# A change to a kernel

A Trainium2 kernel in raw Bass. Each change is traced through the code before it is run; then its result is given, and at the end why.

## The inputs

From the reference program:

~~~python
kernel_name = 'mk_xattn_ffn_d2_seqx_r4_2a03cb'
~~~

The reference program's inputs, by name, type and shape:

~~~text
x: float32 [4, 512, 512]
ctx_2048: float32 [4, 1024, 512]
mask_BxS2_bk0: bool [4, 1024]
L0_xattn_decay: float32 []
L0_xattn_W_in: float32 [512, 512]
L0_xattn_b_in: float32 [512]
L0_xattn_W_out: float32 [512, 512]
L0_xattn_b_out: float32 [512]
L0_xattn_gamma: float32 [512]
L0_xattn_beta: float32 [512]
L0_ffn_SU_ug: float32 [512]
L0_ffn_SU_dp: float32 [2048]
L0_ffn_Wscale_ug: float32 [4096]
L0_ffn_Wscale_dp: float32 [512]
L0_ffn_W_up: float32 [2048, 512]
L0_ffn_W_gate: float32 [2048, 512]
L0_ffn_W_down: float32 [512, 2048]
L1_ffn_gate_kernel: float32 [512, 32]
L1_ffn_gate_proj: float32 [32, 512, 192]
L1_ffn_up_proj: float32 [32, 512, 192]
L1_ffn_down_proj: float32 [32, 192, 512]
~~~

## The kernel

This version passes the check below. Parts that the changes do not touch are left out, as marked.

~~~python
from contextlib import ExitStack
import numpy as np
import concourse.bass as bass
from concourse import mybir
F32 = mybir.dt.float32
F16 = mybir.dt.float16
U8 = mybir.dt.uint8
I32 = mybir.dt.int32
ALU = mybir.AluOpType
ACT = mybir.ActivationFunctionType
AXX = mybir.AxisListType.X
P = 128
B, S, D, T2 = 4, 512, 512, 1024
KC = D // P
TT = S // P
NT = B * TT
INTER = 2048
FC = INTER // P
NE, M, TOPK = 32, 192, 8
# ... lines 20 to 25 left out
NTOK = B * S
NTILE = NTOK * TOPK // P + NE
TABLE = NTILE + 8
LIST = NTOK // P
TW = D + NE
U = 8
AHEAD = U // 2
V = 4
NEWTON = 13
MAGIC = 0x5F3759DF
KEYC = T2 // P
# ... lines 37 to 39 left out
N_S = 32.0
H_S = 64.0
C_S = 64.0
P_S = 1024.0
E_S = 64.0
C_BIN, C_SUG, C_SDP, C_WU, C_WG, C_DEC = 0, KC, 2 * KC, 2 * KC + FC, 2 * KC + 2 * FC, 2 * KC + 3 * FC
# ... lines 46 to 51 stand in the diff
    at = 3 * slot + place
# ... lines 53 to 65 stand in the diff
    return None, None, None
def wait(eng, sem, value):
    if isinstance(value, int) and value <= 0:
        return
    eng.wait_ge(sem, value)
# ... lines 71 to 73 left out
def build(nc, a_x, a_ctxT, a_ctx, a_mask, a_winT, a_woutT, a_cols, a_rows, a_wug, a_wdT,
          a_gk, a_exp, a_ident, a_had, a_tri, d_exp, d_list, d_tok, a_out):
    ctx = ExitStack()
    with ctx:
        def sb(name, shape, dt):
            return ctx.enter_context(nc.sbuf_tensor(name, shape, dt))
        def sem(name):
            return ctx.enter_context(nc.semaphore(name))
        X = sb("X", [P, NT * D], F32)
        HT = sb("HT", [P, 8192], F32)
        Z = sb("Z", [P, TT, D], F32)
        SUMM = sb("SUMM", [P, B, D], F32)
        ROWS = sb("ROWS", [P, 4, D], F32)
        COLS = sb("COLS", [P, NCOL], F32)
        BIG = sb("BIG", [P, 24576], F32)
        EX = sb("EX", [P, 3072], F32)
        ident = sb("ident", [P, P], F32)
        had = sb("had", [P, 2, P], F16)
        st = sb("st", [P, TT, 6], F32)
        mv = sb("mv", [P, TT, 2], F32)
        sm = sb("sm", [P, 16], F32)
        SG = sb("SG", [P, 2, FC], F32)
        cm = sb("cm", [P, KC, B], F32)
        sT = sb("sT", [P, KC, B], F32)
        valid = sb("valid", [P, B], F32)
        attn = sb("attn", [P, 2, 6], F32)
        nw = sb("nw", [P, 4, TT], F32)
        gk = sb("gk", [P, KC, NE], F32)
        gkh = sb("gkh", [P, KC, NE], F16)
        gkl = sb("gkl", [P, KC, NE], F16)
        tri = sb("tri", [P, 4, P], F16)
        RT = sb("RT", [P, 4, TT, NE], F32)
        G = sb("G", [P, 2, TT, NE], F32)
        SEL = sb("SEL", [P, TT, NE], F16)
        SELS = sb("SELS", [P, NE], F16)
        M8 = sb("M8", [P, TT, 8], F32)
        RS = sb("RS", [P, 2, TT], F32)
        RI = sb("RI", [P, 3, TT * NE], I32)
        RP = sb("RP", [P, TT * NE], F32)
        EOFF = sb("EOFF", [P, TT, NE], F32)
# ... lines 114 to 119 stand in the diff
            v = t[:, start:start + n].bitcast(F16)
            if len(shape) == 2:
                return v.rearrange("p (a b) -> p a b", a=shape[0])
            return v
        def f32(t, start, shape):
            v = t[:, start:start + int(np.prod(shape))]
            if len(shape) == 2:
                return v.rearrange("p (a b) -> p a b", a=shape[0])
            return v
        cxT = [f32(BIG, i * 4096, (KC, T2)) for i in range(B)]
        winT = f32(BIG, 16384, (KC, D))
        woutT = f32(BIG, 18432, (KC, D))
        vrow = BIG[:, 20480:20480 + T2]
        ones = BIG[:, 21504:21504 + T2]
        junk = BIG[:, 22528:22528 + T2]
        ssum = EX[0:B, 2048:2048 + D]
        WA = [f32(X, TT * D, (FC, P)), f32(X, 2 * TT * D, (FC, P)), f32(HT, 2048, (FC, P))]
        WB = f32(X, 3 * TT * D, (FC, P))
        Sh = f16(EX, 0, (FC, P))
        Sl = f16(EX, 1024, (FC, P))
        wug = f16(BIG, 0, (FC // 2, 2 * KC * 512))
        wst = [f32(HT, 4096, (KC, 512)), f32(HT, 6144, (KC, 512))]
        wst += [f32(BIG, 8192 + i * 2048, (KC, 512)) for i in range(4)] + wst
        w2h = f16(BIG, 16384, (FC, D))
        w2l = f16(BIG, 20480, (FC, D))
# ... lines 145 to 149 left out
        Z16 = Z[:, :, :].bitcast(F16)
        uh = [Z16[:, :, k * 2 * P:k * 2 * P + P] for k in range(KC)]
        ul = [Z16[:, :, k * 2 * P + P:(k + 1) * 2 * P] for k in range(KC)]
        gs = [EX[:, i * 512:(i + 1) * 512] for i in range(2)]
        af = [EX[:, 1024 + i * 512:1536 + i * 512] for i in range(2)]
        ah = [f16(EX, 2048 + i * 256, (512,)) for i in range(2)]
        al = [f16(EX, 2560 + i * 256, (512,)) for i in range(2)]
        cTst = f32(HT, 4096, (KC, T2))
        cTh = [f16(BIG, i * 8192, (KC, T2)) for i in range(2)]
        cTl = [f16(BIG, i * 8192 + 2048, (KC, T2)) for i in range(2)]
        cNh = [f16(BIG, i * 8192 + 4096, (KEYC, D)) for i in range(2)]
# ... lines 161 to 167 stand in the diff
        pTl = f16(EX, 2560, (KEYC, P))
        spare_rows = BIG[:, 23552:23552 + NE * LIST].bitcast(I32)
        est = [HT[:, 4096 + i * EH:4096 + (i + 1) * EH] for i in range(2)]
# ... lines 171 to 174 left out
        we = f16(BIG, 0, (2 * E16,))
        o = E16
        xg = [BIG[:, o + i * TW:o + (i + 1) * TW] for i in range(U)]
        o += U * TW
        yt = [BIG[:, o + i * D:o + (i + 1) * D] for i in range(V)]
        o += V * D
        xh = [f16(BIG, o + i * D // 2, (KC, P)) for i in range(2)]
        xl = [f16(BIG, o + D + i * D // 2, (KC, P)) for i in range(2)]
        o += 2 * D
        eg = [BIG[:, o + i * M:o + (i + 1) * M] for i in range(2)]
        o += 2 * M
        ea = [BIG[:, o + i * 2 * P:o + (i + 1) * 2 * P] for i in range(2)]
        o += 4 * P
        eah = [f16(BIG, o + i * P, (2 * P,)) for i in range(2)]
        eal = [f16(BIG, o + (2 + i) * P, (2 * P,)) for i in range(2)]
        zrow = BIG[:, o + 4 * P:o + 4 * P + TW]
        o = [0]
        def ex(n, dt=F32, p=P):
            v = EX[0:p, o[0]:o[0] + n]
# ... lines 194 to 200 stand in the diff
        CH = ex(1, F16)
        TWK = ex(4 * TABLE, p=1).rearrange("p (a t) -> p a t", a=4)
        TAB = ex(5 * TABLE, I32, p=1).rearrange("p (a t) -> p a t", a=5)
        TCUM = ex(NE, I32, p=1)
        GIX = ex(U, I32)
        def xt(tile):
            return X[:, bass.ds(tile * D, D)]
        s_const, s_rows, s_wio, s_x, s_gk, s_mask, s_out = (sem(n) for n in (
# ... lines 209 to 212 left out
        s_cT, s_cN = sem("keys_landed"), sem("values_landed")
        s_est = [sem(f"expert_half_landed{i}") for i in range(2)]
        s_eh, s_el, s_el2, s_eo = sem("expert_half_hi"), sem("expert_half_lo"), sem("expert_rows_lo"), sem("expert_half_stored")
# ... lines 216 to 223 left out
        s_tr, s_thi, s_tlo, s_hd = (sem(n) for n in (
            "transposed", "transposed_hi", "transposed_lo", "hadamard_done"))
        s_g, s_u, s_silu, s_a, s_ah, s_al, s_dn, s_x2 = (sem(n) for n in (
# ... lines 227 to 230 left out
        s_bias, s_val = sem("bias_ready"), sem("valid_ready")
        s_cth, s_ctl, s_cnh, s_cnl = (sem(n) for n in ("keys_hi", "keys_lo", "values_hi", "values_lo"))
        s_sc, s_s, s_mx, s_nm, s_p, s_pt, s_pth, s_ptl, s_rc, s_rv, s_rd, s_xr = (sem(n) for n in (
# ... lines 234 to 236 left out
        s_gkh, s_gkl, s_rc0 = sem("router_hi"), sem("router_lo"), sem("router_consts")
        s_lg, s_L, s_m8, s_mr, s_sel, s_dif, s_rex, s_gx, s_gs, s_grc, s_G = (sem(n) for n in (
            "logits_product", "logits_ready", "top8_ready", "top8_replaced", "selection_ready", "logits_minus_max",
            "router_exp", "selected_exp", "selected_sum", "selected_inverse", "routing_weights_ready"))
# ... lines 241 to 244 left out
        s_lst, s_zst, s_gst, s_res, s_zr, s_spare, s_idx = (sem(n) for n in (
# ... lines 246 to 251 left out
        s_add = [sem(f"tile_added{i}") for i in range(V)]
# ... lines 253 to 257 left out
        def _(sp):
            sp.dma_start(COLS[:, :], a_cols).then_inc(s_const, 16)
            for b in range(B):
                sp.dma_start(cxT[b], a_ctxT[b].rearrange("(k p) t -> p k t", p=P)).then_inc(s_cx[b], 16)
            sp.dma_start(winT, a_winT.rearrange("(k p) e -> p k e", p=P)).then_inc(s_wio, 16)
            sp.dma_start(woutT, a_woutT.rearrange("(k p) e -> p k e", p=P)).then_inc(s_wio, 16)
            def load_x(first, last):
                sp.dma_start(X[:, first * D:last * D].rearrange("p (t d) -> p t d", d=D),
                             a_x[first * P:last * P, :].rearrange("(t p) d -> p t d", p=P)).then_inc(s_x, 16)
            load_x(0, TT)
            sp.dma_start(ROWS[:, :, :], a_rows).then_inc(s_rows, 16)
# ... lines 269 to 271 left out
            sp.wait_ge(s_rc0, 1)
# ... lines 273 to 284 left out
            def store_half(e, h):
                dst = d_exp[bass.ds(e, 1), :, :].rearrange("a p w -> p (a w)")
                nl = (EH, EL - EH)[h]
                sp.dma_start(dst[:, h * EH:(h + 1) * EH], eoh).then_inc(s_eo, 16)
                sp.dma_start(dst[:, EW + h * EH:EW + h * EH + nl], eol[:, 0:nl]).then_inc(s_eo, 16)
# ... lines 290 to 293 left out
            load_x(TT, NT)
            with sp.Fori(0, NE - 1) as e:
                for h in range(2):
# ... lines 297 to 308 stand in the diff
                    sp.wait_ge(s_cnl, b)
                sp.dma_start(cNst, a_ctx[b].rearrange("(c p) d -> p c d", p=P)).then_inc(s_cN, 16)
            def store_routed(b):
                rows = d_tok[b * S:(b + 1) * S, :].rearrange("(t p) w -> p t w", p=P)
                sp.wait_ge(s_h, TT * (R_ROUND[b] + 1))
# ... lines 314 to 324 stand in the diff
            load_values(2)
            store_routed(0)
            load_keys(3)
            load_values(3)
            store_routed(1)
            store_routed(2)
            for b in range(B):
                sp.wait_ge(s_xr, TT * (b + 1))
# ... lines 333 to 335 left out
            def load_expert(e, h):
                src = d_exp[bass.ds(e, 1), :, :].rearrange("a p w -> p (a w)")
                sp.dma_start(we[:, h * E16:(h + 1) * E16], src).then_inc(s_wl, 16)
# ... lines 339 to 345 stand in the diff
                sp.wait_ge(s_ids[i], B // 2 * 16 * TT * TOPK)
            sp.dma_start(IDX[:, 0:NE * LIST], d_list.rearrange("(p c) a -> p (c a)", p=P)).then_inc(s_idx, 16)
            sp.wait_ge(s_tab, 1)
# ... lines 349 to 354 left out
            for w in range(V):
                sp.wait_ge(s_add[w], 16 + 16 * (NTILE // V))
        @block.gpsimd
        def _(pool):
            pool.iota(spare_rows, pattern=[[0, NE * LIST]], base=NTOK, channel_multiplier=1).then_inc(s_rc0, 1)
            pool.iota(IDS[:, :], pattern=[[P, NT]], base=0, channel_multiplier=1).then_inc(s_rc0, 1)
# ... lines 361 to 366 stand in the diff
            def load_slice(s):
                pool.dma_start(WA[s % 3], a_wdT[:, s * P:(s + 1) * P].rearrange("(c p) d -> p c d", p=P))\
                    .then_inc(s_wd[s % 3], 16)
# ... lines 370 to 372 left out
            for s in range(4):
                pool.wait_ge(s_wd[s % 3], 16 * (s // 3 + 1))
                src, dst = WA[s % 3], WB
                for n, h in enumerate((1, 2)):
                    i = src.rearrange("p (g t h) d -> p g t (h d)", t=2, h=h)
                    q = dst.rearrange("p (g t h) d -> p g t (h d)", t=2, h=h)
                    if s or n:
                        pool.wait_ge(s_fly, 4 * s + 2 * n)
                    pool.tensor_tensor(q[:, :, 0, :], i[:, :, 0, :], i[:, :, 1, :], ALU.add).then_inc(s_fly, 1)
                    pool.tensor_tensor(q[:, :, 1, :], i[:, :, 0, :], i[:, :, 1, :], ALU.subtract).then_inc(s_fly, 1)
                    src, dst = dst, src
# ... lines 384 to 387 left out
            with pool.Fori(0, B // 2) as it:
# ... lines 389 to 392 left out
                            pool.indirect_dma_start(d_list, bass.IndirectOffsetOnAxis(ap=POS[:, j, t, c:c + 1], axis=0),
                                                    IDC[:, j, t:t + 1], None).then_inc(s_ids[j], 16)
# ... lines 395 to 413 stand in the diff
                    pool.wait_ge(s_add[u % V], n * 16 + 16)
                pool.tensor_copy(GIX[:, u:u + 1], IDX[:, bass.ds(col, 1)]).then_inc(s_gi, 1)
                wait_apart(pool, s_gi, t + 1, s_ppassed)
                pool.indirect_dma_start(xg[u], None, d_tok, bass.IndirectOffsetOnAxis(ap=GIX[:, u:u + 1], axis=0))\
                    .then_inc(s_xg[u], 16)
            def add(t, u):
                first = pool.value_load(TAB[0:1, 4, bass.ds(t, 1)], min_val=0, max_val=NTILE - 1)
                for w in range(V):
                    pool.wait_ge(s_add[w], ((first + (V - 1 - w)) // V) * 16 + 16)
                wait_apart(pool, s_y, t + 1, s_ppassed)
                pool.indirect_dma_start(a_out, bass.IndirectOffsetOnAxis(ap=GIX[:, u:u + 1], axis=0), yt[u % V], None,
                                        compute_op=ALU.add).then_inc(s_add[u % V], 16)
            for t in range(AHEAD):
                gather(t, t, None)
            for u in range(U):
                gather(u + AHEAD, (u + AHEAD) % U, 1 if u + AHEAD >= U else None)
                add(u, u)
            with pool.Fori(1, NTILE // U) as it:
                for u in range(U):
                    t = it * U + u
                    gather(t + AHEAD, (u + AHEAD) % U, it * (U // V) + (u + AHEAD - U) // V + 1)
                    add(t, u)
        @block.scalar
        def _(act):
            act.wait_ge(s_const, 16)
            act.activation(sm[:, 0:1], COLS[:, C_DEC:C_DEC + 1], ACT.Sigmoid).then_inc(s_dec, 1)
            def fold_split_hi(s):
                act.wait_ge(s_fly, 4 * (s + 1))
                wait(act, s_w2p, 4 * s)
                act.activation(Sh, WA[s % 3], ACT.Copy, scale=W_S).then_inc(s_sh, 1)
            def fold_hi(s):
                act.wait_ge(s_w2p, 4 * s + 4)
                act.activation(w2h[:, :, s * P:(s + 1) * P], PS[:, 4:8, :].rearrange("p g (c n) -> p (g c) n", n=P), ACT.Copy,
                               scale=1.0 / N_S).then_inc(s_w2h, 1)
            def ffn_weights_hi(first, last):
                for c in range(first, last):
# ... lines 450 to 452 left out
                    act.activation(wug[:, c, 0:KC * 512], wst[c].rearrange("p k f -> p (k f)"), ACT.Copy, scale=W_S)\
                        .then_inc(s_wuh, 1)
            def transposed_hi(count, dst, bank, scale):
                act.wait_ge(s_tr, count)
# ... lines 457 to 459 left out
                act.activation(dst, src, ACT.Copy, scale=scale).then_inc(s_thi, 1)
            def chunk_hi(b, k):
                transposed_hi(b * 4 + (k + 1), uh[k], 2 + k % 2, COLS[:, C_SUG + k:C_SUG + k + 1])
            def hadamard_hi(b, j):
                act.wait_ge(s_hd, b * 4 + (j + 1))
                act.activation(had_hi(b, j), PS[:, 2 + j % 2, :], ACT.Copy).then_inc(s_thi, 1)
            def ffn_chunk(F, f, p):
                act.wait_ge(s_g, F + 1)
                act.activation(gs[p], PS[:, 0, :], ACT.Silu, scale=SG[:, 1, f]).then_inc(s_silu, 1)
                act.wait_ge(s_a, F + 1)
                act.activation(ah[p], af[p], ACT.Copy).then_inc(s_ah, 1)
            def split_half(e, h):
                act.wait_ge(s_est[h], e * 16 + 16)
                act.wait_ge(s_eo, e * 64 + (1 + 32 * h))
                act.activation(eoh, est[h], ACT.Copy, scale=E_S).then_inc(s_eh, 1)
# ... lines 475 to 499 left out
            def round_hi(q, k, dst, bank):
                transposed_hi(q * 4 + (k + 1), dst, bank, H_S)
# ... lines 502 to 514 left out
            def next_queries(f):
                if f in (9, 10):
                    for k in (2 * f - 18, 2 * f - 17):
                        round_hi(Q_ROUND[0], k, had_hi(0, k), 2 + k % 2)
            with act.Fori(0, B - 1) as b:
                ffn_chunks(b, 0, FC // 2)
                second_half(b, next_ffn(b + 1))
            ffn_chunks(B - 1, 0, FC // 2)
# ... lines 523 to 531 stand in the diff
                wait(act, s_pt, t)
                act.activation(pr, sc, ACT.Exp, bias=attn[:, t % 2, 1:2], accum_out=attn[:, t % 2, 2:3])\
                    .then_inc(s_p, 1)
            def router_exp(b):
                act.wait_ge(s_dif, b + 1)
                act.activation(RT[:, 3, :, :], RT[:, 2, :, :], ACT.Exp).then_inc(s_rex, 1)
            def side(b, slot, place):
                what, of, k = beside(b, slot, place)
                if what == "q":
                    round_hi(Q_ROUND[of], k, had_hi(of, k), 7)
                elif what == "r":
                    round_hi(R_ROUND[of], k, rh[:, k, :], 7)
            act.wait_ge(s_gk, 16)
            act.activation(gkh[:, :, :], gk[:, :, :], ACT.Copy, scale=E_S).then_inc(s_gkh, 1)
            act.wait_ge(s_dn, B * FC)
# ... lines 547 to 549 left out
            for b in range(B):
                for slot in range(TT):
                    t = b * TT + slot
                    act.wait_ge(s_pt, t + 1)
                    wait(act, s_rd, t)
# ... lines 555 to 569 stand in the diff
            router_exp(B - 1)
            def tile_hi(t, p):
                act.wait_ge(s_xt, t + 1)
                act.activation(xh[p], PS[:, p, :].rearrange("p (k n) -> p k n", n=P), ACT.Copy, scale=H_S).then_inc(s_xh, 1)
            def tile_silu(t, p):
                act.wait_ge(s_ug, t + 1)
                act.activation(eg[p], PS[:, 2 + p, 0:M], ACT.Silu, scale=1.0 / (H_S * E_S)).then_inc(s_es, 1)
            def hidden_hi(t, p):
                act.wait_ge(s_at, t + 1)
                act.activation(eah[p], PS[:, 4, 0:2 * P], ACT.Copy).then_inc(s_ah2, 1)
# ... lines 580 to 590 left out
        def _(dve):
# ... lines 592 to 600 left out
            v.tensor_tensor_scan(vrow, sm[:, 0:1].to_broadcast([P, T2]), ones, 0.0, ALU.mult, ALU.add)\
                .then_inc(s_pre, 1)
            dve.wait_ge(s_pre, 4)
            v.reduce_sum(sm[:, 1:2], vrow, AXX).then_inc(s_pre, 1)
            dve.wait_ge(s_pre, 5)
            v.tensor_scalar(sm[:, 2:2 + KC], COLS[:, C_BIN:C_BIN + KC], sm[:, 1:2], 1.0 / T2, ALU.mult, ALU.mult)\
                .then_inc(s_pre, 1)
            for b in range(B):
                dve.wait_ge(s_cx[b], 16)
                for k in range(KC):
                    if b or k:
                        dve.wait_ge(s_ttr, b * KC + k)
                    v.tensor_tensor_reduce(out=junk, in0=cxT[b][:, k, :], in1=vrow[:, ::-1], scale=1.0, scalar=0.0,
                                           op0=ALU.mult, op1=ALU.add, accum_out=cm[:, k, b:b + 1]).then_inc(s_ttr, 1)
            def fold_split_lo(s):
                dve.wait_ge(s_sh, s + 1)
                v.scalar_tensor_tensor(Sl, WA[s % 3], W_S, Sh, ALU.mult, ALU.subtract).then_inc(s_sl, 1)
            def fold_lo(s):
                dve.wait_ge(s_w2h, s + 1)
                v.scalar_tensor_tensor(w2l[:, :, s * P:(s + 1) * P], PS[:, 4:8, :].rearrange("p g (c n) -> p (g c) n", n=P),
                                       1.0 / N_S, w2h[:, :, s * P:(s + 1) * P], ALU.mult, ALU.subtract).then_inc(s_w2l, 1)
            def ffn_weights_lo(first, last):
                for c in range(first, last):
                    dve.wait_ge(s_wuh, c + 1)
                    v.scalar_tensor_tensor(wug[:, c, KC * 512:2 * KC * 512], wst[c].rearrange("p k f -> p (k f)"), W_S,
                                           wug[:, c, 0:KC * 512], ALU.mult, ALU.subtract).then_inc(s_wul, 1)
# ... lines 627 to 633 left out
            def inverse_root(m):
                steps = m * NEWTON
                var, half, y, work = (nw[:, i, :] for i in range(4))
                v.tensor_scalar(var, mv[:, :, 1], EPS, None, ALU.add).then_inc(s_nw, 1)
# ... lines 638 to 640 left out
                v.tensor_scalar(y.bitcast(I32), work.bitcast(I32), -1, MAGIC, ALU.mult, ALU.add).then_inc(s_nw, 1)
                v.tensor_scalar(half, var, -0.5, None, ALU.mult).then_inc(s_nw, 1)
                for i in range((NEWTON - 4) // 3):
                    dve.wait_ge(s_nw, steps + (4 + 3 * i))
                    v.tensor_tensor(work, y, half, ALU.mult).then_inc(s_nw, 1)
                    dve.wait_ge(s_nw, steps + (5 + 3 * i))
                    v.tensor_tensor(work, work, y, ALU.mult).then_inc(s_nw, 1)
                    dve.wait_ge(s_nw, steps + (6 + 3 * i))
                    v.scalar_tensor_tensor(y, work, 1.5, y, ALU.add, ALU.mult).then_inc(s_nw, 1)
                dve.wait_ge(s_nw, steps + NEWTON)
            def normalise(q, tile, rstd, dst):
                wait(dve, s_tr, q * 4)
                for t in range(TT):
                    v.tensor_scalar(dst[:, t, :], xt(tile + t), mv[:, t, 0:1], rstd[:, t:t + 1],
                                    ALU.subtract, ALU.mult).then_inc(s_h, 1)
            def mixer_ln(b, stage):
                tile = b * TT
                rstd = nw[:, 2, :]
                if stage == 0:
                    moments(b * 3, lambda t: xt(tile + t))
                elif stage == 1:
                    inverse_root(b * 3)
                    for t in range(TT):
                        v.scalar_tensor_tensor(Z[:, t, :], xt(tile + t), rstd[:, t:t + 1], summ(b), ALU.mult, ALU.add)\
                            .then_inc(s_z, 1)
                elif stage == 2:
                    wait_apart(dve, s_z, b * 16 + 4, s_passed)
                    moments(b * 3 + 1, lambda t: Z[:, t, :])
                elif stage == 3:
                    inverse_root(b * 3 + 1)
                    for t in range(TT):
                        v.scalar_tensor_tensor(Z[:, t, :], Z[:, t, :], mv[:, t, 0:1], ROWS[:, 0, :],
                                               ALU.subtract, ALU.mult).then_inc(s_z, 1)
                    for t in range(TT):
                        v.tensor_tensor(xt(tile + t), xt(tile + t), ROWS[:, 1, :], ALU.add).then_inc(s_z, 1)
                elif stage == 4:
                    for t in range(TT):
                        dve.wait_ge(s_z, b * 16 + (9 + t))
                        v.scalar_tensor_tensor(xt(tile + t), Z[:, t, :], rstd[:, t:t + 1], xt(tile + t),
                                               ALU.mult, ALU.add).then_inc(s_z, 1)
                elif stage == 5:
                    wait_apart(dve, s_z, b * 16 + 16, s_passed)
                    moments(b * 3 + 2, lambda t: xt(tile + t))
                elif stage == 6:
                    inverse_root(b * 3 + 2)
                else:
                    normalise(b, tile, rstd, Z)
            def layer_norm(q, b, dst):
                moments(q + 2 * B, lambda t: xt(b * TT + t))
                inverse_root(q + 2 * B)
                normalise(q, b * TT, nw[:, 2, :], dst)
            def summ(b):
                return SUMM[:, :, :].rearrange("p b d -> p (b d)")[:, bass.ds(b * D, D)]
            def chunk_lo(b, k):
                dve.wait_ge(s_thi, b * 8 + (k + 1))
                v.scalar_tensor_tensor(ul[k], PS[:, 2 + k % 2, :].rearrange("p (a n) -> p a n", n=P),
                                       COLS[:, C_SUG + k:C_SUG + k + 1], uh[k], ALU.mult, ALU.subtract).then_inc(s_tlo, 1)
            def hadamard_lo(b, j):
                dve.wait_ge(s_thi, b * 8 + (5 + j))
                v.tensor_tensor(had_lo(b, j), PS[:, 2 + j % 2, :], had_hi(b, j), ALU.subtract).then_inc(s_tlo, 1)
            def ffn_chunk(F, f, p):
                dve.wait_ge(s_silu, F + 1)
                dve.wait_ge(s_u, F + 1)
                v.scalar_tensor_tensor(af[p], PS[:, 1, :], SG[:, 0, f], gs[p], ALU.mult, ALU.mult).then_inc(s_a, 1)
                dve.wait_ge(s_ah, F + 1)
                v.tensor_tensor(al[p], af[p], ah[p], ALU.subtract).then_inc(s_al, 1)
            def split_half(e, h):
                dve.wait_ge(s_eh, e * 2 + (h + 1))
                if h == 0:
                    v.scalar_tensor_tensor(eol, est[0], E_S, eoh, ALU.mult, ALU.subtract).then_inc(s_el, 1)
                else:
                    nl = EL - EH
                    v.scalar_tensor_tensor(eol[:, 0:nl], est[1][:, 0:nl], E_S, eoh[:, 0:nl], ALU.mult, ALU.subtract)\
                        .then_inc(s_el2, 1)
                    dve.wait_ge(s_el2, e + 1)
                    v.scalar_tensor_tensor(eoh[ML:P, nl:EH], est[1][ML:P, nl:EH], E_S, eoh[ML:P, nl:EH],
                                           ALU.mult, ALU.subtract).then_inc(s_el, 1)
            def ffn_add(b):
                dve.wait_ge(s_dn, b * FC + FC)
                for t in range(TT):
                    v.scalar_tensor_tensor(Z[:, t, :], PS[:, 4 + t, :], N_S / (U_S * W_S * INTER ** 0.5), ROWS[:, 3, :], ALU.mult, ALU.mult)\
                        .then_inc(s_y2, 1)
                for t in range(TT):
                    dve.wait_ge(s_y2, b * TT + (t + 1))
                    v.tensor_tensor(xt(b * TT + t), xt(b * TT + t), Z[:, t, :], ALU.add).then_inc(s_x2, 1)
# ... lines 726 to 729 left out
            for k in range(KC):
                v.tensor_scalar(sT[:, k, :], PS[:, 0, k * B:(k + 1) * B], 1.0 / T2, sm[:, 2 + k:3 + k],
                                ALU.mult, ALU.add).then_inc(s_sT, 1)
# ... lines 733 to 736 left out
            def spread(b):
                dve.wait_ge(s_smp, b + 1)
                v.tensor_tensor(SUMM[:, b, :], PS[:, 2 + b % 2, :], ROWS[:, 2, :], ALU.add).then_inc(s_summ, 1)
# ... lines 740 to 782 left out
            def round_lo(q, k, hi, lo, bank):
                dve.wait_ge(s_thi, copied_before(q) + k + 1)
                v.scalar_tensor_tensor(lo, PS[:, bank, :], H_S, hi, ALU.mult, ALU.subtract).then_inc(s_tlo, 1)
            with dve.Fori(0, FC // 4) as i:
                for p in range(2):
                    ffn_chunk((B - 1) * FC + i * 2 + p, bass.ds(i * 2 + p, 1), p)
                    split_half((B - 1) * (FC // 2) + i, p)
            for f in range(FC // 2, FC):
                ffn_chunk((B - 1) * FC + f, slice(f, f + 1), f % 2)
                split_half((B - 1) * (FC // 2) + f // 2, f % 2)
                if f == 8:
                    layer_norm(Q_ROUND[0], 0, Z)
                if f in (9, 10):
# ... lines 796 to 811 stand in the diff
            def softmax_tile(t):
                p, b = t % 2, t // TT
                dve.wait_ge(s_sc, t + 1)
                wait(dve, s_p, t)
                v.scalar_tensor_tensor(sc, PS[:, 2 * p:2 * p + 2, :].rearrange("p a n -> p (a n)"),
                                       D ** -0.5 / (H_S * C_S), bias[:, b * T2:(b + 1) * T2], ALU.mult, ALU.add)\
                    .then_inc(s_s, 1)
                dve.wait_ge(s_s, t + 1)
                v.reduce_max(attn[:, p, 0:1], sc, AXX).then_inc(s_mx, 1)
                dve.wait_ge(s_mx, t + 1)
                v.tensor_scalar(attn[:, p, 1:2], attn[:, p, 0:1], -1.0, None, ALU.mult).then_inc(s_nm, 1)
            def readout_add(t):
# ... lines 824 to 827 left out
                v.tensor_tensor(attn[:, p, 4:5], attn[:, p, 3:4], valid[:, b:b + 1], ALU.mult).then_inc(s_rv, 1)
                dve.wait_ge(s_rv, t + 1)
                dve.wait_ge(s_rd, t + 1)
                v.scalar_tensor_tensor(xt(t), PS[:, 6, :], attn[:, p, 4:5], xt(t), ALU.mult, ALU.add).then_inc(s_xr, 1)
            def choose(b):
                j = b % 2
                dve.wait_ge(s_lg, b + 1)
                v.tensor_scalar(RT[:, 0, :, :], PS[:, 7, 0:TT * NE].rearrange("p (t e) -> p t e", e=NE),
                                1.0 / (H_S * E_S), None, ALU.mult).then_inc(s_L, 1)
                wait_apart(dve, s_L, b + 1, s_passed)
                for t in range(TT):
                    v.max(M8[:, t, :], RT[:, 0, t, :]).then_inc(s_m8, 1)
                wait_apart(dve, s_m8, b * TT + TT, s_passed)
                for t in range(TT):
                    v.match_replace(RT[:, 1, t, :], M8[:, t, :], RT[:, 0, t, :], -3e38).then_inc(s_mr, 1)
                v.tensor_tensor(RT[:, 2, :, :], RT[:, 0, :, :], M8[:, :, 0:1].to_broadcast([P, TT, NE]), ALU.subtract)\
                    .then_inc(s_dif, 1)
                dve.wait_ge(s_mr, b * TT + TT)
                v.tensor_tensor(SEL[:, :, :], RT[:, 0, :, :], RT[:, 1, :, :], ALU.not_equal).then_inc(s_sel, 1)
                dve.wait_ge(s_sel, b + 1)
                dve.wait_ge(s_rex, b + 1)
                v.tensor_tensor(RT[:, 1, :, :], SEL[:, :, :], RT[:, 3, :, :], ALU.mult).then_inc(s_gx, 1)
                dve.wait_ge(s_gx, b + 1)
                v.reduce_sum(RS[:, 0, :], RT[:, 1, :, :], AXX).then_inc(s_gs, 1)
                dve.wait_ge(s_gs, b + 1)
                v.reciprocal(RS[:, 1, :], RS[:, 0, :]).then_inc(s_grc, 1)
                dve.wait_ge(s_grc, b + 1)
                wait(dve, s_gst, 16 * (b - 1))
                v.scalar_tensor_tensor(G[:, j, :, :], RT[:, 1, :, :], 1.0 / E_S,
                                       RS[:, 1, :].unsqueeze(2).to_broadcast([P, TT, NE]), ALU.mult, ALU.mult).then_inc(s_G, 1)
            def place(b):
# ... lines 859 to 865 left out
                v.tensor_tensor(RP[:, :], RI[:, 1, :], RI[:, 2, :], ALU.add).then_inc(s_ro, 1)
                dve.wait_ge(s_ro, steps + 3)
                v.tensor_tensor(RP[:, :], RP[:, :], EOFF[:, :, :].rearrange("p t e -> p (t e)"), ALU.add).then_inc(s_ro, 1)
# ... lines 869 to 874 left out
                v.tensor_copy(IDC[:, j, :], IDS[:, bass.ds(b * TT, TT)]).then_inc(s_idc, 1)
                dve.wait_ge(s_idc, b + 1)
                dve.wait_ge(s_ro, steps + (5 + TT))
                v.tensor_scalar(POS[:, j, :, :], M8[:, :, :], -1.0, None, ALU.add).then_inc(s_pos, 1)
# ... lines 879 to 889 stand in the diff
                layer_norm(R_ROUND[b], b, Z)
            def side(b, slot, place_):
                what, of, k = beside(b, slot, place_)
                if what == "q":
                    round_lo(Q_ROUND[of], k, had_hi(of, k), had_lo(of, k), 7)
# ... lines 895 to 902 stand in the diff
                    dve.wait_ge(s_pth, t + 1)
# ... lines 904 to 909 stand in the diff
                    if slot == 0 and b:
# ... lines 911 to 925 stand in the diff
            route_ln(B - 1)
            for k in range(KC):
# ... lines 928 to 934 stand in the diff
            v.tensor_scalar(CI[0:NE, 1:2], CI[0:NE, 0:1], 7, None, ALU.logical_shift_right).then_inc(s_tq, 1)
            dve.wait_ge(s_tq, 2)
# ... lines 937 to 941 left out
            v.tensor_scalar(TCMP[0:NE, :], TROW[0:NE, :], CE[0:NE, 0:1], None, ALU.is_ge).then_inc(s_tq, 1)
            dve.wait_ge(s_tp, 3)
            erow, start = PS[0:1, 2, 0:TABLE], PS[0:1, 2, TABLE:2 * TABLE]
            trow = TROW[0:1, :]
            v.tensor_scalar(TAB[:, 0, :], erow, NE - 1.0, None, ALU.min).then_inc(s_tq, 1)
            v.tensor_scalar(TAB[:, 1, :], erow, NE - 1.0, 1.0, ALU.min, ALU.add).then_inc(s_tq, 1)
            v.scalar_tensor_tensor(TWK[:, 0, :], erow, float(LIST), trow, ALU.mult, ALU.add).then_inc(s_tq, 1)
            v.tensor_tensor(TWK[:, 2, :], trow, start, ALU.subtract).then_inc(s_tq, 1)
            v.tensor_scalar(TCUM[:, :], PS[0:1, 2, 2 * TABLE:2 * TABLE + NE], 1.0, None, ALU.add).then_inc(s_tq, 1)
# ... lines 951 to 953 left out
            v.tensor_tensor(TWK[:, 1, :], TWK[:, 0, :], start, ALU.subtract).then_inc(s_tq, 1)
            v.scalar_tensor_tensor(TWK[:, 3, :], erow, float(NE), TWK[:, 2, :], ALU.is_ge, ALU.mult).then_inc(s_tq, 1)
            dve.wait_ge(s_tq, 15)
            v.tensor_scalar(TAB[:, 2, :], TAB[:, 2, :], E16, None, ALU.mult).then_inc(s_tq, 1)
# ... lines 958 to 963 stand in the diff
                v.scalar_tensor_tensor(xl[p], PS[:, p, :].rearrange("p (k n) -> p k n", n=P), H_S, xh[p],
                                       ALU.mult, ALU.subtract).then_inc(s_xl, 1)
            def hidden_lo(t, p):
                dve.wait_ge(s_ah2, t + 1)
                v.tensor_tensor(eal[p], PS[:, 4, 0:2 * P], eah[p], ALU.subtract).then_inc(s_al2, 1)
# ... lines 969 to 973 left out
            def weigh(t, u, n):
                e = dve.value_load(TAB[0:1, 0, bass.ds(t, 1)], min_val=0, max_val=NE - 1)
                dve.wait_ge(s_ed, t + 2)
                dve.wait_ge(s_add[u % V], n * 16 + 16)
                v.tensor_scalar(yt[u % V], PS[:, 5 + u % 2, :], xg[u][:, bass.ds(e + D, 1)], None, ALU.mult).then_inc(s_y, 1)
# ... lines 979 to 981 left out
            with dve.Fori(0, NTILE // U) as it:
                for u in range(U):
# ... lines 984 to 987 left out
                    weigh(t, u, it * (U // V) + u // V)
        @block.tensor
        def _(pe):
# ... lines 991 to 1004 left out
            for b in range(B):
                wait(pe, s_summ, b - 1)
                mm(PS[:, 2 + b % 2, :], ident[0:B, b:b + 1].to_broadcast([B, P]), ssum, start=True, stop=True).then_inc(s_smp, 1)
            def fold(s):
                pe.wait_ge(s_sl, s + 1)
                wait(pe, s_w2l, s)
# ... lines 1011 to 1016 left out
            def transpose_chunk(src, bank, k):
                for t in range(TT):
                    last = nc.tensor.transpose(PS[:, bank, t * P:(t + 1) * P], src[:, t, k * P:(k + 1) * P], ident[:, :])
                last.then_inc(s_tr, 1)
            def chunk_in_turn(E, k):
                wait(pe, s_tlo, E + (k - 1))
# ... lines 1023 to 1047 left out
            def down(F, f, p, first, end):
# ... lines 1049 to 1054 left out
                last.then_inc(s_dn, 1)
# ... lines 1056 to 1098 left out
            def scores(t):
                p, b, slot = t % 2, t // TT, t % TT
                wait(pe, s_s, t - 1)
                if slot == 0:
                    pe.wait_ge(s_ctl, b + 1)
                    pe.wait_ge(s_tlo, copied_before(Q_ROUND[b]) + KC)
                for n in range(2):
                    for k in range(KC):
                        ts = slice(slot * P, (slot + 1) * P)
                        last = three(PS[:, 2 * p + n, :], had_hi(b, k)[:, ts], had_lo(b, k)[:, ts],
                                     cTh[b % 2][:, k, n * 512:(n + 1) * 512], cTl[b % 2][:, k, n * 512:(n + 1) * 512],
                                     k == 0, k == KC - 1)
                last.then_inc(s_sc, 1)
            def chunk_alone(src, q, k, ranked):
                if k == 0:
                    pe.wait_ge(s_h, q * TT + TT)
                    wait(pe, s_rk, ranked)
                pe.wait_ge(s_tlo, copied_before(q) + k)
                transpose_chunk(src, 7, k)
            def logits(q):
# ... lines 1119 to 1125 left out
            def rank(b):
# ... lines 1127 to 1133 left out
                    last = mm(out, tri[:, 2, :], SELS[:, :], start=False, stop=True)
                last.then_inc(s_rkp, 1)
            pe.wait_ge(s_gkl, 1)
# ... lines 1137 to 1151 stand in the diff
                    pe.wait_ge(s_p, t + 1)
                    wait(pe, s_ptl, t)
                    for c in range(KEYC):
                        last = nc.tensor.transpose(PS[:, 4 + c // 4, (c % 4) * P:(c % 4 + 1) * P], pr[:, c * P:(c + 1) * P], ident[:, :])
                    last.then_inc(s_pt, 1)
                    side(b, slot, 0)
                    if t < NT - 1:
                        scores(t + 1)
                    side(b, slot, 1)
                    pe.wait_ge(s_ptl, t + 1)
                    wait(pe, s_xr, t)
                    if slot == 0:
# ... lines 1164 to 1168 left out
                    side(b, slot, 2)
            pe.wait_ge(s_h, TT * (R_ROUND[B - 1] + 1))
            for k in range(KC):
                transpose_chunk(Z, k, k)
            logits(R_ROUND[B - 1])
            rank(B - 1)
# ... lines 1175 to 1179 left out
            mm(PS[0:1, 2, 0:TABLE], tri[0:NE, 2, 0:1], TCMP[0:NE, :], start=True, stop=True)
            mm(PS[0:1, 2, TABLE:2 * TABLE], CH[0:NE, 0:1], TCMP[0:NE, :], start=True, stop=True)
            mm(PS[0:1, 2, 2 * TABLE:2 * TABLE + NE], CH[0:NE, 1:2], tri[0:NE, 3, 0:NE], start=True, stop=True)\
# ... lines 1183 to 1251 left out
    before = np.triu(np.ones((P, P)))
# ... lines 1253 to 1281 left out
~~~

## The check

Each version is built for the chip and then run in the instruction-level simulator with its race detector on. The run must end, and the outputs must be finite and agree with the reference within bounds. A version can fail by a data race, a semaphore race, a deadlock, NaN or inf, wrong values, a read of memory that it has not written, or a refusal by the build. The simulator fills memory that was never written with NaN and refuses most reads of bytes that still belong to an earlier tile.

## Change 1, to the kernel above

~~~diff
--- before.py
+++ after.py
@@ -46,6 +46,7 @@
 NCOL = C_DEC + 1
 Q_ROUND = {0: 4, 1: 5, 2: 6, 3: 8}
 R_ROUND = {0: 7, 1: 9, 2: 10, 3: 11}
+CHOOSE = (None, 3, 3, 2)
 def copied_before(q):
     return KC * (q + min(q, B))
 def beside(b, slot, place):
@@ -53,13 +54,13 @@
     chunks = []
     if b == 0:
         chunks += [(2 + k, "q", 1, k) for k in range(KC)]
-    if b + 2 < B:
-        chunks.append((11, "q", b + 2, 0))
-    if 0 < b < B - 1:
-        chunks += [(k - 1, "q", b + 1, k) for k in range(1, KC)]
-    if b:
-        chunks += [(3 + k, "r", b - 1, k) for k in range(KC)]
-        chunks += [(7, "logits", b - 1, 0), (8, "rank", b - 1, 0)]
+    elif b < B - 1:
+        chunks += [(k, "q", b + 1, k) for k in range(KC)]
+        chunks += [(4 + k, "r", b - 1, k) for k in range(KC)]
+        chunks += [(8, "logits", b - 1, 0), (10, "rank", b - 1, 0)]
+    else:
+        chunks += [(2 + k, "r", b - 1, k) for k in range(KC)]
+        chunks += [(6, "logits", b - 1, 0), (7, "rank", b - 1, 0)]
     for when, *what in chunks:
         if when == at:
             return what
@@ -114,6 +115,8 @@
         POS = sb("POS", [P, 2, TT, 8], I32)
         IDS = sb("IDS", [P, NT], I32)
         IDC = sb("IDC", [P, 2, TT], I32)
+        TROW = sb("TROW", [P, TABLE], F32)
+        first = sb("first", [1, 16], F32)
         PS = ctx.enter_context(nc.psum_tensor("PS", [P, 8, 512], F32))
         def f16(t, start, shape):
             n = int(np.prod(shape)) // 2
@@ -161,7 +164,8 @@
         cNl = [f16(BIG, i * 8192 + 6144, (KEYC, D)) for i in range(2)]
         cNst = f32(BIG, 16384, (KEYC, D))
         bias = BIG[:, 20480:24576]
-        mask = EX[:, 0:1024].bitcast(U8)
+        cT0 = f32(BIG, 8192, (KC, T2))
+        mask = BIG[:, 12288:13312].bitcast(U8)
         sc = EX[:, 0:1024]
         pr = EX[:, 1024:2048]
         pTh = f16(EX, 2048, (KEYC, P))
@@ -194,7 +198,6 @@
             o[0] += n
             return v if dt is F32 else v.bitcast(dt)
         IDX = ex(NE * LIST + 1, I32)
-        TROW = ex(TABLE)
         TCMP = ex(TABLE // 2, F16)
         CE = ex(1)
         CI = ex(2, I32)
@@ -297,12 +300,15 @@
                     sp.wait_ge(s_el, e * 2 + (h + 1))
                     store_half(e, h)
                     load_half(e + 1, h)
-            for h in range(2):
-                sp.wait_ge(s_el, 2 * NE - 1 + h)
-                store_half(NE - 1, h)
+            sp.wait_ge(s_el, 2 * NE - 1)
+            store_half(NE - 1, 0)
+            sp.wait_ge(s_u, B * FC)
+            sp.dma_start(cT0, a_ctxT[0].rearrange("(k p) t -> p k t", p=P)).then_inc(s_cT, 16)
+            sp.dma_start(mask, a_mask).then_inc(s_mask, 16)
+            sp.wait_ge(s_el, 2 * NE)
+            store_half(NE - 1, 1)
             def load_keys(b):
-                if b:
-                    sp.wait_ge(s_ctl, b)
+                sp.wait_ge(s_ctl, b)
                 sp.dma_start(cTst, a_ctxT[b].rearrange("(k p) t -> p k t", p=P)).then_inc(s_cT, 16)
             def load_values(b):
                 if b:
@@ -314,11 +320,9 @@
                 sp.dma_start(rows[:, :, 0:D], Z[:, :, :]).then_inc(s_zst, 16)
                 sp.wait_ge(s_G, b + 1)
                 sp.dma_start(rows[:, :, D:TW], G[:, b % 2, :, :]).then_inc(s_gst, 16)
+            sp.wait_ge(s_dn, B * FC)
+            load_values(0)
             sp.wait_ge(s_eo, 1 + 64 * NE)
-            load_keys(0)
-            sp.wait_ge(s_dn, B * FC)
-            sp.dma_start(mask, a_mask).then_inc(s_mask, 16)
-            load_values(0)
             load_keys(1)
             load_values(1)
             load_keys(2)
@@ -339,7 +343,7 @@
             load_expert(0, 0)
             sp.wait_ge(s_wl, 16)
             load_expert(1, 1)
-            sp.wait_ge(s_zr, 3)
+            sp.wait_ge(s_zr, 1)
             sp.dma_start(d_tok[NTOK:NTOK + P, :], zrow).then_inc(s_spare, 16)
             sp.dma_start(a_out[NTOK:NTOK + P, :], zrow[:, 0:D]).then_inc(s_spare, 16)
             for i in range(2):
@@ -361,6 +365,10 @@
             pool.iota(EOFF[:, :, :], pattern=[[0, TT], [LIST, NE]], base=1, channel_multiplier=0,
                       allow_small_or_imprecise_dtypes=True).then_inc(s_rc0, 1)
             pool.memset(SELS[:, :], 0.0).then_inc(s_ss, 1)
+            pool.iota(TROW[:, :], pattern=[[1, TABLE]], base=0, channel_multiplier=0,
+                      allow_small_or_imprecise_dtypes=True).then_inc(s_rc0, 1)
+            for w in range(V):
+                pool.dma_start(first[:, 4 * w:4 * w + 4], a_x[0:1, 4 * w:4 * w + 4]).then_inc(s_add[w], 16)
             pool.sem_inc(s_idu, 1)
             pool.sem_inc(s_eo, 1)
             pool.sem_inc(s_ed, 1)
@@ -395,19 +403,12 @@
                 for j in range(2):
                     pool.wait_ge(s_ids[j], it * (16 * TT * TOPK) + 16 * TT * TOPK)
                 pool.sem_inc(s_idu, 1)
-            pool.wait_ge(s_xr, NT)
-            pool.memset(zrow, 0.0).then_inc(s_zr, 1)
-            pool.iota(IDX[:, NE * LIST:NE * LIST + 1], pattern=[[0, 1]], base=NTOK, channel_multiplier=1).then_inc(s_zr, 1)
-            pool.iota(TROW, pattern=[[1, TABLE]], base=0, channel_multiplier=0,
-                      allow_small_or_imprecise_dtypes=True).then_inc(s_zr, 1)
             pool.wait_ge(s_idx, 16)
             pool.wait_ge(s_tab, 1)
             pool.wait_ge(s_zst, 16 * B)
             pool.wait_ge(s_gst, 16 * B)
             pool.wait_ge(s_res, 16 * B)
             pool.wait_ge(s_spare, 32)
-            for w in range(V):
-                pool.dma_start(yt[w][0:1, :], d_tok[NTOK:NTOK + 1, 0:D]).then_inc(s_add[w], 16)
             def gather(t, u, n):
                 col = pool.value_load(TAB[0:1, 3, bass.ds(t, 1)], min_val=0, max_val=NE * LIST)
                 if n is not None:
@@ -523,9 +524,10 @@
             second_half(B - 1, next_queries)
             def keys_hi(b):
                 act.wait_ge(s_cT, b * 16 + 16)
-                act.activation(cTh[b % 2], cTst, ACT.Copy, scale=C_S).then_inc(s_cth, 1)
+                act.activation(cTh[b % 2], cTst if b else cT0, ACT.Copy, scale=C_S).then_inc(s_cth, 1)
             def values_hi(b):
                 act.wait_ge(s_cN, b * 16 + 16)
+                act.wait_ge(s_val, 1)
                 act.activation(cNh[b % 2], cNst, ACT.Copy, scale=C_S).then_inc(s_cnh, 1)
             def exp_tile(t):
                 act.wait_ge(s_nm, t + 1)
@@ -555,15 +557,15 @@
                     act.activation(pTh, PS[:, 4:6, :].rearrange("p b (c n) -> p (b c) n", n=P), ACT.Copy, scale=P_S)\
                         .then_inc(s_pth, 1)
                     side(b, slot, 0)
+                    if slot == CHOOSE[b]:
+                        router_exp(b - 1)
                     side(b, slot, 1)
                     if t < NT - 1:
                         exp_tile(t + 1)
-                    if slot == 0 and b < B - 1:
+                    if slot == (1 if b else 0) and b < B - 1:
                         keys_hi(b + 1)
-                    if slot == 1 and b < B - 1:
+                    if slot == (2 if b else 1) and b < B - 1:
                         values_hi(b + 1)
-                    if slot == 2 and b:
-                        router_exp(b - 1)
                     side(b, slot, 2)
             for k in range(KC):
                 round_hi(R_ROUND[B - 1], k, rh[:, k, :], k)
@@ -796,16 +798,9 @@
                     for k in (2 * f - 18, 2 * f - 17):
                         round_lo(Q_ROUND[0], k, had_hi(0, k), had_lo(0, k), 2 + k % 2)
             ffn_add(B - 1)
-            dve.wait_ge(s_mask, 16)
-            v.tensor_scalar(bias, mask, 1.0, 1e30, ALU.subtract, ALU.mult).then_inc(s_bias, 1)
-            v.reduce_max(valid[:, :], mask.rearrange("p (b t) -> p b t", b=B), AXX).then_inc(s_val, 1)
-            dve.wait_ge(s_val, 1)
-            v.tensor_scalar(valid[:, :], valid[:, :], 1.0 / (P_S * C_S), None, ALU.mult).then_inc(s_val, 1)
-            dve.wait_ge(s_bias, 1)
-            dve.wait_ge(s_x2, NT)
             def keys_lo(b):
                 dve.wait_ge(s_cth, b + 1)
-                v.scalar_tensor_tensor(cTl[b % 2], cTst, C_S, cTh[b % 2], ALU.mult, ALU.subtract).then_inc(s_ctl, 1)
+                v.scalar_tensor_tensor(cTl[b % 2], cTst if b else cT0, C_S, cTh[b % 2], ALU.mult, ALU.subtract).then_inc(s_ctl, 1)
             def values_lo(b):
                 dve.wait_ge(s_cnh, b + 1)
                 v.scalar_tensor_tensor(cNl[b % 2], cNst, C_S, cNh[b % 2], ALU.mult, ALU.subtract).then_inc(s_cnl, 1)
@@ -879,11 +874,9 @@
                 v.reduce_sum(RT[:, 0, 0, :], SEL[:, :, :].rearrange("p t e -> p e t"), AXX).then_inc(s_ro, 1)
                 dve.wait_ge(s_ro, steps + (6 + TT))
                 v.tensor_tensor(SELS[:, :], SELS[:, :], RT[:, 0, 0, :], ALU.add).then_inc(s_ss, 1)
-            dve.wait_ge(s_val, 2)
-            dve.wait_ge(s_rc0, 3)
+            dve.wait_ge(s_rc0, 4)
             dve.wait_ge(s_gkh, 1)
             v.scalar_tensor_tensor(gkl[:, :, :], gk[:, :, :], E_S, gkh[:, :, :], ALU.mult, ALU.subtract).then_inc(s_gkl, 1)
-            dve.wait_ge(s_x2, NT)
             def route_ln(b):
                 dve.wait_ge(s_xr, (b + 1) * TT)
                 wait(dve, s_zst, 16 * b)
@@ -895,8 +888,15 @@
                 elif what == "r":
                     round_lo(R_ROUND[of], k, rh[:, k, :], rl[:, k, :], 7)
             keys_lo(0)
+            dve.wait_ge(s_mask, 16)
+            v.tensor_scalar(bias, mask, 1.0, 1e30, ALU.subtract, ALU.mult).then_inc(s_bias, 1)
+            dve.wait_ge(s_bias, 1)
             softmax_tile(0)
+            v.reduce_max(valid[:, :], mask.rearrange("p (b t) -> p b t", b=B), AXX).then_inc(s_val, 1)
+            dve.wait_ge(s_val, 1)
+            v.tensor_scalar(valid[:, :], valid[:, :], 1.0 / (P_S * C_S), None, ALU.mult).then_inc(s_val, 1)
             values_lo(0)
+            dve.wait_ge(s_val, 2)
             for b in range(B):
                 for slot in range(TT):
                     t = b * TT + slot
@@ -904,6 +904,8 @@
                     v.scalar_tensor_tensor(pTl, PS[:, 4:6, :].rearrange("p b (c n) -> p (b c) n", n=P), P_S, pTh,
                                            ALU.mult, ALU.subtract).then_inc(s_ptl, 1)
                     side(b, slot, 0)
+                    if slot == CHOOSE[b]:
+                        choose(b - 1)
                     if t < NT - 1:
                         softmax_tile(t + 1)
                     side(b, slot, 1)
@@ -911,15 +913,13 @@
                         route_ln(b - 1)
                     if slot == 0 and b == 0:
                         layer_norm(Q_ROUND[1], 1, ROWS)
-                    if slot == 1 and b < B - 1:
+                    if slot == (2 if b else 1) and b < B - 1:
                         keys_lo(b + 1)
-                    if slot == 2 and b:
-                        choose(b - 1)
-                    if slot == 2 and b < B - 1:
+                    if slot == (3 if b else 2) and b < B - 1:
                         values_lo(b + 1)
-                    if slot == 3 and b:
+                    if slot == CHOOSE[b]:
                         place(b - 1)
-                    if slot == 3 and b + 2 < B:
+                    if slot == (1 if b else 3) and b + 2 < B:
                         layer_norm(Q_ROUND[b + 2], b + 2, ROWS)
                     readout_add(t)
                     side(b, slot, 2)
@@ -928,7 +928,8 @@
                 round_lo(R_ROUND[B - 1], k, rh[:, k, :], rl[:, k, :], k)
             choose(B - 1)
             place(B - 1)
-            dve.wait_ge(s_zr, 3)
+            v.memset(zrow, 0.0).then_inc(s_zr, 1)
+            v.tensor_scalar(IDX[:, NE * LIST:NE * LIST + 1], IDS[:, 0:1], NTOK, None, ALU.add).then_inc(s_zr, 1)
             dve.wait_ge(s_tp, 1)
             v.tensor_scalar(CI[0:NE, 0:1], PS[0:NE, 0, 0:1], P - 1.0, None, ALU.add).then_inc(s_tq, 1)
             dve.wait_ge(s_tq, 1)
@@ -958,6 +959,7 @@
             v.tensor_scalar(TAB[:, 3, :], TWK[:, 1, :], float(NE * LIST), None, ALU.min).then_inc(s_tq, 1)
             v.tensor_tensor(TAB[:, 4, :], TWK[:, 3, :], start, ALU.add).then_inc(s_tq, 1)
             dve.wait_ge(s_tq, 18)
+            dve.wait_ge(s_zr, 2)
             dve.sem_inc(s_tab, 1)
             def tile_lo(t, p):
                 dve.wait_ge(s_xh, t + 1)
@@ -1137,15 +1139,15 @@
             def side(b, slot, place):
                 what, of, k = beside(b, slot, place)
                 if what == "q":
-                    chunk_alone(ROWS, Q_ROUND[of], k, max(b - 1 + (slot == 3), 0))
+                    chunk_alone(ROWS, Q_ROUND[of], k, max(b - 1, 0))
                 elif what == "r":
                     chunk_alone(Z, R_ROUND[of], k, of)
                 elif what == "logits":
                     logits(R_ROUND[of])
                 elif what == "rank":
                     rank(of)
+            scores(0)
             pe.wait_ge(s_x2, NT)
-            scores(0)
             for b in range(B):
                 for slot in range(TT):
                     t = b * TT + slot
~~~

### Trace

1. The diff, hunk by hunk.
 - `CHOOSE` and `beside`: new slots for the query, router, logits and rank chunks (bank 7; `s_tr`, `s_thi`, `s_tlo`).
 - `TROW` and `first`: new SBUF tensors. `TROW` leaves `EX`.
 - `cT0` at BIG 8192..12288; `mask` moves from `EX` to BIG 12288..13312.
 - SP: keys 0 and the mask load after `s_u`; values 0 after `s_dn`; `s_zr` wait falls from 3 to 1.
 - Pool: `TROW` iota early (`s_rc0`), first `s_add` increments from `a_x`; late memset, iotas and `s_xr` wait removed.
 - Scalar: `keys_hi` reads `cT0`, `values_hi` waits `s_val`, `router_exp`, keys and values change slots.
 - Vector: mask work after `keys_lo(0)`, two `s_x2` waits removed, `choose`/`place`/`layer_norm` reslotted, `zrow` and the last `IDX` column written here, `s_zr` 2 before `s_tab`.
 - Tensor: a different `ranked` argument, `scores(0)` before the `s_x2` wait.

2. Space: `TROW` adds 672 bytes and `first` 64. The tensors come to: X and HT 65536, Z, SUMM and ROWS 24576, COLS 228, BIG 98304, EX 12288, the small ones and routing tensors 10112. That is 211044, and 211780 with the new ones, against about 208 KiB usable by the Trainium skill's SBUF page. It fits with about 1 KiB left.

3. Does the early `cT0` or mask DMA overwrite live `wug`? `wug` fills BIG 0..16384, 2048 per chunk, so 8192..13312 is chunks 4 to 6. `sp.wait_ge(s_u, B * FC)` is 64, the last up product. The lines ordering the gate and up products are left out, but the last feed-forward chunk uses only `wug` chunk 7 (14336..16384), and matmuls complete in program order by the Trainium skill's TensorE page. The overlap is ordered.

4. Can SP stall there? The `s_u` wait stands before the store of half 1 of expert 31. The Scalar `split_half(31, 1)` needs `s_eo` at 31*64+33 = 2017, which the store of half 0, issued before that wait, supplies. `s_u` can reach 64.

5. Are `cT0` and `mask` overwritten early? `cTh[1]` begins at 8192, but `keys_hi(1)` waits for `s_cT` 32, whose DMA follows `sp.wait_ge(s_ctl, b)` with b = 1, after the Vector read of `cT0`. `cNh[1]` at 12288 covers the mask; `values_hi` has `act.wait_ge(s_val, 1)`, and the reduction giving that increment is the mask's last read, the bias read having been waited through `s_bias`. Both close.

6. `scores(0)` before `s_x2`: it writes banks 0 and 1, while `ffn_add(3)` reads banks 4 to 7. The earlier readers of 0 and 1 precede the `s_ctl` increment it waits on. The Vector queue's removed `s_x2` waits are replaced for later X reads by PE `s_x2` → `s_pt` → `s_pth`. That holds.

7. `TROW` has `dve.wait_ge(s_rc0, 4)` for its four iotas. `zrow` (13440..13984 if `E16` is 4608, a line left out) is set after `route_ln(3)`, which waits for all 16 `s_xr`. `IDX` column 512 is IDS[:, 0] + 2048, that is p + 2048, exact in fp32, and `s_zr` 2 precedes `s_tab`. Each first `s_add` increment lands before any add can pass its floor of 16. No fault here.

8. The new chunk table. For b = 0, positions 2..5 are Q1, round 5. For b = 1, `(k, "q", b + 1, k)` gives round 6 at 0, 1, 2, 3, then round 7 (R0) at 4..7, logits 8, rank 10. For b = 2, rounds 8 and 9 follow likewise. For b = 3, round 10 is at 2..5. The round order 5, 6, 7, 8, 9, 10, 11 is rising, and the `layer_norm` calls rise the same way. Positions are 3*slot + place, so round 6 k = 3 is at slot 1 place 0. Before the change k = 1, 2, 3 stood at 0, 1, 2.

9. Does the Vector queue wait for a round that needs its own later work? At b = 1, slot 0 (t = 4) its order is: `pTl`, `side(…, 0)`, `softmax_tile(5)`, `side(…, 1)`, `route_ln(0)` under the unchanged `if slot == 0 and b:`, `readout_add(4)`, `side(…, 2)`. `route_ln(0)` calls `layer_norm(R_ROUND[0], …)`, whose `normalise` has `wait(dve, s_tr, q * 4)`: q = 7, so 28. Round r leaves `s_tr` at 4r + 4, as `round_hi`'s `q * 4 + (k + 1)` shows, so 28 is round 6 with k = 3 included.

10. The Tensor queue at t = 4: k = 0 at place 0, k = 1 at place 1, the readout, k = 2 at place 2. The k = 2 chunk waits for `s_tlo` at `copied_before(6)` + 2 = 40 + 2; the Vector `side` calls 0 and 1 have supplied 41 and 42. `s_tr` reaches 27. At t = 5, `s_p` 6 can come from `softmax_tile(5)`, the transposes of `pr` run, and `side(1, 1, 0)` starts k = 3. `chunk_alone` does `pe.wait_ge(s_tlo, copied_before(q) + k)` = 43.

11. Who raises `s_tlo` to 43? Only `round_lo` of round 6, k = 2, at position 2: the Vector `side(1, 0, 2)`, issued after `route_ln(0)` and `readout_add(4)`. The Vector queue is held at `s_tr` 28, which only the k = 3 transposes supply, and those are held at `s_tlo` 43. The probability transposes raise `s_pt`, not `s_tr`, so nothing else can help. In the earlier version k = 3 needed only the k = 2 work of place 1, before `route_ln`.

12. Can timing avoid it? Both queues take these instructions in program order and both thresholds are fixed, so every schedule arrives there. At b = 2 the same arrangement would recur with rounds 8 and 9, but is not reached.

13. Weighing: the relocated buffers, removed waits and new operands close. The cycle between `s_tr` 28 and `s_tlo` 43 in batch 1, slot 0 is certain, and comes before any output is stored by the routed part. The forecast is a deadlock.

Verdict before the run: it deadlocks (chance of passing: 3 in 100).

### Result

The version deadlocked.

~~~text
DeadlockException: Deadlock detected!
simulate(): machine quiescent with 48 timeline(s) still parked — deadlock:
  core 0 I-152: parked on SemWait { wait: SyncWait { sync_type: semaphore, id: 150, ant_name: Some("normalised"), wait_mode: sem_ge_imm, wait_value: Some(32), wait_reg: None }, receive_overhead_ns: 0 }
  core 0 I-2305: parked on SemWait { wait: SyncWait { sync_type: semaphore, id: 151, ant_name: Some("transposed"), wait_mode: sem_ge_imm, wait_value: Some(28), wait_reg: None }, receive_overhead_ns: 8 }
  core 0 I-312: parked on SemWait { wait: SyncWait { sync_type: semaphore, id: 203, ant_name: Some("places_ready"), wait_mode: sem_ge_reg, wait_value: None, wait_reg: Some("Pool_tmp_309") }, receive_overhead_ns: 8 }
  core 0 I-3904: parked on SemWait { wait: SyncWait { sync_type: semaphore, id: 151, ant_name: Some("transposed"), wait_mode: sem_ge_imm, wait_value: Some(28), wait_reg: None }, receive_overhead_ns: 7 }
[cut]
~~~

## Trying a fix

Steps 9 to 11 found it: I-2305 is the Vector wait for "transposed" 28. "normalised" 32 is the SP wait in store_routed(0). The slip recurs in batch 1, slot 1: layer_norm(8) needs `s_tr` 32, supplied only at position 7. With the `q * 4` waits as they stand, both calls must follow the older transposes.

~~~diff
--- before.py
+++ after.py
@@ -909,7 +909,7 @@
                     if t < NT - 1:
                         softmax_tile(t + 1)
+                    if b and slot == (1 if b < B - 1 else 0):
+                        route_ln(b - 1)
                     side(b, slot, 1)
-                    if slot == 0 and b:
-                        route_ln(b - 1)
                     if slot == 0 and b == 0:
                         layer_norm(Q_ROUND[1], 1, ROWS)
@@ -920,5 +920,5 @@
                     if slot == CHOOSE[b]:
                         place(b - 1)
-                    if slot == (1 if b else 3) and b + 2 < B:
+                    if slot == 3 and b + 2 < B:
                         layer_norm(Q_ROUND[b + 2], b + 2, ROWS)
                     readout_add(t)
~~~

In batches 1 and 2, `route_ln` now follows the Vector side call for k = 3 and precedes the position 4 chunk that needs it. Batch 3 keeps slot 0, before position 2. Round 8 is normalised at slot 3, after position 7 and before batch 2. The rounds still rise from 7 to 11. The risk is a second fault in the routed part, which the failing run never reached; the choose, place and store orders appear to close. Chance of passing: 85 in 100.

The patched version passed the check.

The pass confirms that no cycle is left in the simulator; it was not run on a chip. The patch cures the fault, but no run tested the round 8 hunk alone. It gives up slot 0 for `route_ln` in batches 1 and 2 and slot 1 for round 8. "I-2305 is the Vector wait" is unproven: Scalar's `round_hi` also waits for 28. The blocks are built Scalar first, so I-2305 is likely Scalar and I-3904 Vector. The Tensor wait for `s_tlo` 43 is not in the printed part of the message; it follows from the code.

## Why change 1 failed

The rule is that an in-order queue cannot pass a wait that only its own later work can satisfy; it comes from the code's program order and fixed thresholds. Round 8 was protected before the change by standing in slot 3, after round 7 k = 3 at position 6. A chip would hang too: the Trainium skill's page on debugging hangs names unsatisfiable semaphore waits.

The trace in hindsight. The forecast was right, and steps 8 to 11 decided it. One further cycle was left unnamed in the trace: `layer_norm(Q_ROUND[b + 2], …)` at batch 1, slot 1. The first cycle hides it, so no run showed it; the patched version puts that call back in slot 3. Step 3 rested partly on left-out product lines and step 7 on a left-out `E16`. The patched version keeps the moved buffers, so its pass settles those doubts for the simulator only.

To carry over. When work chunks move between slots of in-order queues, recompute every counting wait that covers all earlier rounds, and check that no counted chunk now depends on work issued after the wait on the same queue.
